# A change to a kernel

A Trainium2 kernel in raw Bass. Each change is traced through the code before it is run; then its result is given, and at the end why.

## The inputs

From the reference program:

~~~python
kernel_name = 'mk_macaron_d1_jaxref_r4_401141'
_drawn_inputs = setup_inputs
def setup_inputs(seed: int=0):
    np.random.seed(seed)
    _w = jnp.asarray
    def _L0_attn_setup():
        import jax, jax.numpy as jnp
        import numpy as np
        B, L, D, H = (2, 512, 256, 16)
        d = D // H
        key = jax.random.key(seed)
        ks = jax.random.split(key, 6)
        X = jax.random.normal(ks[0], (B, L, D), dtype=jnp.float32)
        scale = 0.02
        Wq = scale * jax.random.normal(ks[1], (D, D), dtype=jnp.float32)
        Wk = scale * jax.random.normal(ks[2], (D, D), dtype=jnp.float32)
        Wv = scale * jax.random.normal(ks[3], (D, D), dtype=jnp.float32)
        Wc = scale * jax.random.normal(ks[4], (D, D), dtype=jnp.float32)
        Ltri = scale * jax.random.normal(ks[5], (H, d, d), dtype=jnp.float32)
        return {'X': X, 'Wq': Wq, 'Wk': Wk, 'Wv': Wv, 'Wc': Wc, 'Ltri': Ltri}
    _L0_attn_in = _L0_attn_setup()
    def _L0_ffn_setup():
        import math
        import jax, jax.numpy as jnp
        import numpy as np
        TOP_K = 2
        CAP_FACTOR = 1.25
        CLAMP = 10000.0
        key = jax.random.key(seed)
        k1, k2, k3, k4, k5 = jax.random.split(key, 5)
        B, S, D, F, E = (4, 512, 256, 1024, 8)
        std = 0.02
        return {'x': jax.random.normal(k1, (B, S, D), dtype=jnp.float32), 'Wr': jax.random.normal(k2, (D, E), dtype=jnp.float32) * std, 'W1': jax.random.normal(k3, (E, D, F), dtype=jnp.float32) * std, 'W3': jax.random.normal(k4, (E, D, F), dtype=jnp.float32) * std, 'W2': jax.random.normal(k5, (E, F, D), dtype=jnp.float32) * std}
    _L0_ffn_in = _L0_ffn_setup()
    _d = {'L0_attn_X': _L0_attn_in['X'], 'L0_attn_Wq': _L0_attn_in['Wq'], 'L0_attn_Wk': _L0_attn_in['Wk'], 'L0_attn_Wv': _L0_attn_in['Wv'], 'L0_attn_Wc': _L0_attn_in['Wc'], 'L0_attn_Ltri': _L0_attn_in['Ltri'], 'L0_ffn_Wr': _L0_ffn_in['Wr'], 'L0_ffn_W1': _L0_ffn_in['W1'], 'L0_ffn_W3': _L0_ffn_in['W3'], 'L0_ffn_W2': _L0_ffn_in['W2']}
    _x0 = _d['L0_attn_X']
    _d['L0_attn_X'] = jax.random.normal(jax.random.fold_in(jax.random.key(seed), 1), (4, 2048, 256), dtype=_x0.dtype)
    del _x0
    return _d
def setup_inputs(seed=0):
    import zlib
    import numpy as np
    out = dict(_drawn_inputs(seed))
    spreads = {}
    factors = {'L0_attn_Wq': 3.036,
     'L0_attn_Wk': 2.973,
     'L0_attn_Wv': 3.026,
     'L0_attn_Wc': 2.998,
     'L0_attn_Ltri': 4.086,
     'L0_ffn_Wr': 12.063,
     'L0_ffn_W1': 3.937,
     'L0_ffn_W3': 3.898,
     'L0_ffn_W2': 3.884}
    for name, (base, spread) in spreads.items():
        noise = np.random.default_rng([zlib.crc32(name.encode()), seed]).standard_normal(out[name].shape)
        drawn = base * np.exp(spread * noise) if base else spread * noise
        out[name] = jnp.asarray(drawn.astype(out[name].dtype))
    for name, factor in factors.items():
        out[name] = (out[name] * factor).astype(out[name].dtype)
    return out
~~~

## The kernel

This version passes the check below. Parts that the changes do not touch are left out, as marked.

~~~python
from contextlib import ExitStack
import concourse.bass as bass
from concourse import mybir
F32 = mybir.dt.float32
F32R = mybir.dt.float32r
BF16 = mybir.dt.bfloat16
I32 = mybir.dt.int32
U32 = mybir.dt.uint32
ALU = mybir.AluOpType
ACT = mybir.ActivationFunctionType
AX_X = mybir.AxisListType.X
P = 128
T = 4 * 2048
D = 256
KD = D // P
E = 8
TOPK = 2
F = 1024
KF = F // P
CAP = -(-T * TOPK * 5 // (4 * E))
# ... lines 21 to 23 left out
NC = 4
GT = NC * P
G = T // GT
GB = 2048 // GT
TS = 256
# ... lines 29 to 34 left out
PIECE = WCOLS // PIECES
NR = 8
GR = T // (NR * P)
ROWS = T + TS
# ... lines 39 to 44 left out
def wait(eng, sem, value):
    if isinstance(value, int) and value <= 0:
        return
    eng.wait_ge(sem, value)
def wait_alone(eng, sem, value, passed):
    eng.wait_ge(sem, value)
    eng.sem_inc(passed, 1)
def mm3(pe, out, a, b, first, last):
    pe.matmul(out, a[0], b[0], start=first, stop=False)
    pe.matmul(out, a[0], b[1], start=False, stop=False)
    return pe.matmul(out, a[1], b[0], start=False, stop=last)
# ... lines 56 to 62 left out
    def sem(self, name):
        return self.ctx.enter_context(self.nc.semaphore(self.prefix + name))
# ... lines 65 to 77 left out
class Norm:
# ... lines 79 to 86 left out
    def deviation(self, dve, src):
        for c in range(self.n):
            dve.bn_stats(self.stats[:, c, :], src(c))
        dve.drain()
        for c in range(self.n):
            dve.bn_aggr(self.mv[:, c, :], self.stats[:, c, :])
        dve.drain()
# ... lines 94 to 103 stand in the diff
        ins.then_inc(done, 1)
    def run(self, dve, src, dst, done):
        self.deviation(dve, src)
        for c in range(self.n):
            ins = dve.tensor_scalar(dst[:, c, :], src(c), self.mv[:, c, 0:1], self.rstd[:, c:c + 1],
                                    ALU.subtract, ALU.mult)
        ins.then_inc(done, 1)
class Router:
    def __init__(self, m, k, n, turn_banks, lg_bank, rank_bank, table, bufs, xnT=None, at=0):
# ... lines 113 to 119 left out
        self.idx = m.sb("r_idx", [P, n, TOPK])
        self.oh = m.sb("r_oh", [P, n, TOPK, E])
# ... lines 122 to 125 left out
        self.prob = m.sb("r_prob", [P, n, TOPK])
        self.pos = m.sb("r_pos", [P, n, E])
        self.ohpos = m.sb("r_ohpos", [P, n, TOPK, E])
        self.slotf = m.sb("r_slotf", [P, n, TOPK])
        self.slot = m.sb("r_slot", [P, n, TOPK], I32)
        self.row = m.sb("r_row", [P, n, TOPK], I32)
        self.col = m.sb("r_col", [P, n, TOPK], I32)
        self.rank = m.sb("r_rank", [P, n, TOPK])
        self.drop = m.sb("r_drop", [P, n, TOPK])
        self.at = m.sb("r_at", [P, n, TOPK])
        self.entry = [m.sb(f"r_entry{b}", [P, n, TOPK, 2]) for b in range(bufs)]
        self.entry_at = [m.sb(f"r_entry_at{b}", [P, n, TOPK], I32) for b in range(bufs)]
# ... lines 138 to 140 left out
        self.xn_ready = m.sem("r_xn_ready")
# ... lines 142 to 146 left out
        self.chosen_ready = m.sem("r_chosen_ready")
        self.rank_made = m.sem("r_rank_made")
        self.rank_read = m.sem("r_rank_read")
        self.entry_ready = m.sem("r_entry_ready")
        self.entered = [m.sem(f"r_entered{b}") for b in range(bufs)]
# ... lines 152 to 157 left out
    def transposes(self, pe, g, xn):
        pe.wait_ge(self.xn_ready, g + 1)
        for b in range(self.n // 2):
# ... lines 161 to 163 left out
            for c in range(2):
                for h in range(KD):
                    at = (h * 2 + c) * P
                    ins = pe.transpose(bank[:, at:at + P], xn[:, 2 * b + c, h * P:(h + 1) * P], self.k.ident[:])
            ins.then_inc(self.turned, 1)
    def keep_xnT(self, act, g):
        for b in range(self.n // 2):
            act.wait_ge(self.turned, self.n // 2 * g + b + 1)
            bank = self.turn_banks[b % len(self.turn_banks)]
            act.activation(self.xnT[:, :, b * 2 * P:(b + 1) * 2 * P],
                           bank[:].rearrange("p (h t) -> p h t", h=KD), ACT.Copy).then_inc(self.xnT_ready, 1)
    def logits(self, pe, g):
        pe.wait_ge(self.xnT_ready, self.n // 2 * (g + 1))
        for c in range(self.n):
            at = self.LG_AT + c * E
            for h in range(KD):
                ins = pe.matmul(self.lg_bank[:, at:at + E], self.xnT[:, h, c * P:(c + 1) * P], self.k.wr[:, h, :],
                                start=(h == 0), stop=(h == KD - 1))
        ins.then_inc(self.lg_made, 1)
    def choose(self, dve, g):
# ... lines 184 to 195 left out
        dve.tensor_copy(self.idx[:], self.topi[:, :, 0:TOPK])
        dve.drain()
        dve.tensor_tensor(self.oh[:], self.k.expert[:].unsqueeze(1).unsqueeze(1).broadcast_to([P, n, TOPK, E]),
                          self.idx[:].unsqueeze(3).broadcast_to([P, n, TOPK, E]), ALU.is_equal)
        dve.drain()
        dve.tensor_tensor(self.chosen[:], self.oh[:, :, 0, :], self.oh[:, :, 1, :],
                          ALU.add).then_inc(self.chosen_ready, 1)
# ... lines 203 to 207 left out
    def ranks(self, pe, g):
        n, out = self.n, self.rank_out()
        pe.wait_ge(self.chosen_ready, g + 1)
        pe.wait_ge(self.seen_ready, g + 1)
        pe.matmul(out, self.k.before[:], self.chosen[:], start=True, stop=False)
        for c in range(1, n):
            pe.matmul(out[:, c:n, :], self.k.ones[:],
                      self.chosen[:, c - 1:c, :].broadcast_to([P, n - c, E]), start=False, stop=False)
# ... lines 216 to 222 stand in the diff
        dve.tensor_reduce(self.more[:], self.chosen[:].rearrange("p c e -> p e c"), AX_X, ALU.add)
        dve.drain()
        dve.tensor_tensor(self.seen[:], self.seen[:], self.more[:], ALU.add).then_inc(self.seen_ready, 1)
        dve.tensor_tensor(self.ohpos[:], self.oh[:], self.pos[:].unsqueeze(2).broadcast_to([P, n, TOPK, E]), ALU.mult)
        dve.wait_ge(self.exp_ready, g + 1)
        dve.tensor_scalar(self.den[:], self.exp[:], 1.0, 1e-12, ALU.add, ALU.add)
        dve.drain()
# ... lines 230 to 235 stand in the diff
        dve.drain()
        dve.tensor_scalar(self.row[:], self.slot[:], P - 1, None, ALU.bitwise_and)
        dve.tensor_scalar(self.col[:], self.slot[:], P.bit_length() - 1, None, ALU.logical_shift_right)
        dve.tensor_scalar(self.drop[:], self.rank[:], float(CAP), DROPPED, ALU.is_ge, ALU.mult)
        dve.drain()
        dve.scalar_tensor_tensor(self.at[:], self.row[:], float(SCOLS), self.col[:], ALU.mult, ALU.add)
        wait(dve, self.entered[b], entered)
        token = self.k.token[:].rearrange("p (g c) -> p g c", c=n)
        token = token[:, g] if isinstance(g, int) else token[:, bass.ds(g, 1)].rearrange("p o c -> p (o c)")
        dve.tensor_copy(entry[:, :, :, 0].bitcast(I32), token.unsqueeze(2).broadcast_to([P, n, TOPK]))
        dve.tensor_scalar(entry[:, :, :, 1], self.prob[:], 0.5, None, ALU.mult)
        dve.drain()
        dve.tensor_tensor(entry_at[:], self.at[:], self.drop[:], ALU.add).then_inc(self.entry_ready, 1)
    def enter(self, pool, g, b):
        wait_alone(pool, self.entry_ready, g + 1, self.k.passed)
        for c in range(self.n):
            for j in range(TOPK):
                pool.indirect_dma_start(
                    self.table, bass.IndirectOffsetOnAxis(ap=self.entry_at[b][:, c, j:j + 1], axis=0),
                    self.entry[b][:, c, j, :], None,
                    bounds_check=SLOTS - 1, oob_is_err=False).then_inc(self.entered[b], 16)
    def count(self, pe, groups):
        pe.wait_ge(self.seen_ready, groups + 1)
        pe.wait_ge(self.rank_read, groups)
# ... lines 260 to 277 left out
class Setup:
# ... lines 279 to 304 left out
    def make_masks(self, pool):
# ... lines 306 to 312 left out
        pool.iota(k.later_i[:], pattern=[[0, G // GB], [1, GB]], base=0, channel_multiplier=0)
# ... lines 314 to 356 left out
    def high_parts(self, act):
        k = self.k
        act.wait_ge(self.loads, 16 * 6)
        act.activation(k.wqk[0][:], self.raw_qk[:], ACT.Copy).then_inc(self.split, 1)
        act.activation(k.wvk[0][:], self.raw_vk[:], ACT.Copy).then_inc(self.split, 1)
        act.wait_ge(self.bbd_made, 1)
        act.activation(self.bbd[:], self.pb[:, 0:KD * P].rearrange("p (a n) -> p a n", a=KD),
                       ACT.Copy).then_inc(self.bbd_ready, 1)
        act.wait_ge(self.fold_made, 1)
        act.activation(k.fold[0][:], self.pm[:].rearrange("p (a n) -> p a n", a=KD), ACT.Copy).then_inc(self.split, 1)
    def fold_heads(self, pe):
        pe.wait_ge(self.tri_ready, KD)
        for a in range(KD):
            ins = pe.matmul(self.pb[:, a * P:(a + 1) * P], self.lbd[:, a, :], self.lbd[:, a, :], start=True, stop=True)
        ins.then_inc(self.bbd_made, 1)
        pe.wait_ge(self.bbd_ready, 1)
        for a in range(KD):
            ins = pe.matmul(self.pm[:, a * D:(a + 1) * D], self.bbd[:, a, :], self.wc[:, a, :], start=True, stop=True)
        ins.then_inc(self.fold_made, 1)
def piece(t, q):
    return t[:, q * PIECE:(q + 1) * PIECE]
def load_expert(sp, w, e, raw, raw_loaded, n):
    w1, w3, w2 = w
    pick = (lambda t: t[e]) if isinstance(e, int) else (lambda t: t[bass.ds(e, 1)].rearrange("o a b -> (o a) b"))
    for q in range(PIECES):
        wait(sp, raw_loaded[q % 2], 16 * (PIECES // 2 * n + q // 2))
        if q * PIECE < W2AT:
            kk, col = divmod(q * PIECE, 2 * F)
            src = pick(w1 if col < F else w3)[kk * P:(kk + 1) * P, col % F:col % F + PIECE]
            dst = piece(raw, q)
        else:
            row = (q * PIECE - W2AT) // D * P
            src = pick(w2)[row:row + PIECE // D * P, :].rearrange("(k p) d -> p k d", p=P)
            dst = piece(raw, q).rearrange("p (k d) -> p k d", d=D)
        sp.dma_start(dst, src).then_inc(raw_loaded[q % 2], 16)
# ... lines 392 to 397 left out
def route_phase(nc, k, attention, x_in, xn_out, x1_out, out, tables, w, slot_a, raw, raw_loaded, tiles_out):
    ntile, first_tile = tiles_out
    with ExitStack() as ctx:
        m = Memory(nc, ctx, "r1_")
        xin = [m.sb(f"xin{s}", [P, NR, D]) for s in range(2)]
        xn = [m.sb(f"xn{s}", [P, NR, D]) for s in range(2)]
        zeros = m.sb("zeros", [P, D])
        unfilled = m.sb("unfilled", [P, SCOLS, 2])
        turn_banks = [m.ps(f"turn{i}") for i in range(4)]
# ... lines 407 to 417 left out
        def group(t, g):
            return t[g] if isinstance(g, int) else t[bass.ds(g, 1)].rearrange("o p c d -> p (o c) d")
# ... lines 420 to 425 left out
        with nc.Block() as block:
            @block.sync
            def _(sp):
                def load(g, s):
                    sp.dma_start(xin[s][:], group(x_g, g)).then_inc(x_loaded[s], 16)
                def next_load(i, s):
                    sp.wait_ge(r.xn_ready, 2 * i + s + 1)
                    sp.wait_ge(x_copied[s], 16 * i + 16)
                    load(2 * i + s + 2, s)
                load(0, 0)
                su.load_router(sp)
                load(1, 1)
                su.load(sp)
                for s in range(2):
                    next_load(0, s)
                load_expert(sp, w, 0, raw, raw_loaded, 0)
                with sp.Fori(1, GR // 2 - 1) as i:
                    for s in range(2):
                        next_load(i, s)
                sp.wait_ge(w_low, 1)
                load_expert(sp, w, 1, raw, raw_loaded, 1)
                wait_raw(sp, raw_loaded, 1)
            @block.scalar
            def _(act):
# ... lines 450 to 456 left out
                def step(g, s, i):
                    act.wait_ge(x_loaded[s], 16 * i + 16)
                    act.dma_start(group(x1_g, g), xin[s][:]).then_inc(x_copied[s], 16)
                    r.keep_xnT(act, g)
                    act.dma_start(group(xn_g, g), xn[s][:]).then_inc(xn_stored[s], 16)
# ... lines 462 to 466 left out
                act.activation(slot_a[0][:], raw[:], ACT.Copy).then_inc(w_high, 1)
# ... lines 468 to 472 left out
            def _(dve):
                def ln(g, s, i):
                    dve.wait_ge(x_loaded[s], 16 * (i + 1))
                    wait(dve, xn_stored[s], 16 * i)
                    norm.run(dve, lambda c: xin[s][:, c, :], xn[s], r.xn_ready)
                def step(g, s, i, last=False):
                    r.choose(dve, g)
                    r.place(dve, g, s, 16 * NR * TOPK * i)
                    if not last:
# ... lines 482 to 499 left out
                step(GR - 2, 0, GR // 2 - 1, last=True)
                step(GR - 1, 1, GR // 2 - 1, last=True)
# ... lines 502 to 505 left out
            def _(pool):
# ... lines 507 to 509 left out
                for s in range(2):
                    pool.wait_ge(r.entered[s], 16 * NR * TOPK * (GR // 2))
            @block.tensor
            def _(pe):
                def step(g, s, i):
                    r.transposes(pe, g, xn[s])
                    wait(pe, r.chosen_ready, g)
                    r.logits(pe, g)
                    wait(pe, r.rank_read, g)
# ... lines 519 to 528 left out
def expert_phase(nc, k, name, xn, acc, table, w, slot_a, raw, raw_loaded, tiles, loaded):
    ntile, first_tile = tiles
    with ExitStack() as ctx:
# ... lines 532 to 549 left out
        psy = m.ctx.enter_context(nc.psum_tensor(name + "psy", [P, 2, 512], F32))
# ... lines 551 to 581 left out
        with nc.Block() as block:
            @block.sync
            def _(sp):
                sp.dma_start(entries[:].rearrange("p n s c -> p (n s c)"),
                             table.rearrange("(p n) c -> p (n c)", p=P)).then_inc(entries_loaded, 16)
                if loaded > 2:
                    load_expert(sp, w, 1, raw, raw_loaded, loaded - 1)
                with sp.Fori(0, E - 2) as e:
                    sp.wait_ge(w_low, PIECES * (e + 2))
                    load_expert(sp, w, e + 2, raw, raw_loaded, e + loaded)
                sp.wait_ge(w_low, PIECES * E)
                load_expert(sp, w, 0, raw, raw_loaded, loaded + E - 2)
                wait_raw(sp, raw_loaded, loaded + E - 2)
            @block.gpsimd
            def _(pool):
                def gather():
                    for sub in range(2):
                        pool.indirect_dma_start(
                            xrow[:, sub, :], None, xn,
# ... lines 601 to 612 left out
                def add_last(g):
                    pool.wait_ge(y_added, 32 * g + 32)
                    wait_alone(pool, held, g + 1, k.passed)
                    pool.tensor_copy(y_weight[:], held_weight[:])
                    pool.tensor_copy(y_token[:], held_token[:]).then_inc(y_meta, 1)
                def tile(e, s, t, g):
                    at = bass.ds(e * TPE + t, 1)
                    wait_alone(pool, x_turned, g + 1, k.passed)
                    pool.tensor_copy(token[:], entries[:, at, :, 0].rearrange("p o s -> p (o s)").bitcast(I32)
                                     ).then_inc(token_ready, 1)
                    wait_alone(pool, token_ready, g + 1, k.passed)
                    gather()
                    add_last(g)
                    wait_alone(pool, y_meta, g + 1, k.passed)
                    hold(at)
                    wait_alone(pool, y_kept, g + 1, k.passed)
# ... lines 629 to 634 left out
                wait_alone(pool, held, 1, k.passed)
# ... lines 636 to 639 left out
                wait_alone(pool, x_turned, n + 1, k.passed)
                gather()
                add_last(n)
                wait_alone(pool, y_meta, n + 1, k.passed)
                wait_alone(pool, y_kept, n + 1, k.passed)
                add()
                wait_alone(pool, y_added, 32 * n + 64, k.passed)
                wait_alone(pool, x_loaded, 32 * n + 32, k.passed)
            @block.tensor
            def _(pe):
                pe.nop().then_inc(x_turned, 1)
                pe.nop().then_inc(y_made, 1)
                def turn(n_loaded):
                    pe.wait_ge(x_loaded, n_loaded)
                    for half in range(KD):
                        for sub in range(2):
                            at = half * TS + sub * P
                            ins = pe.transpose(psx[:, at:at + P], xrow[:, sub, half * P:(half + 1) * P], k.ident[:])
                    ins.then_inc(x_turned, 1)
                def tile(e, s, t, g):
# ... lines 660 to 668 left out
                    for j in range(FJ):
                        pe.wait_ge(hid_ready, 4 * g + j + 1)
                        for fi in range(2):
                            f = 2 * j + fi
                            for ps, base in ((ps1[j % 2], 0), (ps3[j % 2], F)):
                                for kk in range(KD):
                                    ins = mm3(pe, ps[:, fi * TS:(fi + 1) * TS], wt(kk * 2 * F + base + f * P),
                                              (xT[0][:, kk, :], xT[1][:, kk, :]), kk == 0, kk == KD - 1)
                        ins.then_inc(h_made, 1)
                    turn(32 * g + 64)
                    pe.wait_ge(y_kept, g + 1)
                    for j in range(FJ):
                        pe.wait_ge(h_ready, 4 * g + j + 1)
                        for fi in range(2):
                            f = 2 * j + fi
                            for sub in range(2):
                                at = f * TS + sub * P
                                ins = mm3(pe, psy[:, sub, 0:D], (h[0][:, at:at + P], h[1][:, at:at + P]), w2t(f),
                                          f == 0, f == KF - 1)
                    ins.then_inc(y_made, 1)
                turn(32)
# ... lines 690 to 693 left out
            def _(act):
                def high_w(e, s, q):
                    wait_raw(act, raw_loaded, e + loaded - 1, q)
                    act.activation(piece(slots[1 - s][0], q), piece(raw, q), ACT.Copy).then_inc(w_high, 1)
                def high_x(n):
                    act.wait_ge(x_turned, n)
                    act.activation(xT[0][:], psx[:].rearrange("p (k t) -> p k t", k=KD), ACT.Copy).then_inc(x_high, 1)
                def tile(e, s, t, g):
                    if first_of(t):
                        act.wait_ge(y_made, g + 1)
                    for j in range(FJ):
# ... lines 705 to 708 left out
                        act.activation(h[0][:, j * 512:(j + 1) * 512], hid[:, j % 2, :], ACT.Copy).then_inc(h_high, 1)
# ... lines 710 to 718 left out
                    for sub in range(2):
                        ins = act.activation(yrow[:, sub, :], psy[:, sub, 0:D], ACT.Copy, scale=y_weight[:, sub:sub + 1])
                    ins.then_inc(y_kept, 1)
# ... lines 722 to 727 left out
            def _(dve):
# ... lines 729 to 734 left out
                def low_x(n):
                    dve.wait_ge(x_high, n)
                    dve.tensor_tensor(xT[1][:], psx[:].rearrange("p (k t) -> p k t", k=KD), xT[0][:].bitcast(F32),
                                      ALU.subtract).then_inc(x_ready, 1)
                def tile(e, s, t, g):
# ... lines 740 to 750 left out
                    low_x(g + 2)
# ... lines 752 to 754 left out
                low_x(1)
                experts(dve, tile)
def middle_phase(nc, k, x1_in, xn_out, x2_out, table, tiles_out):
    ntile, first_tile = tiles_out
    with ExitStack() as ctx:
        m = Memory(nc, ctx, "mi_")
        x1 = m.sb("x1", [P, 2, NC, D])
        shared = m.sb("xn", [P, NC * D])
        xn = shared[:].rearrange("p (c d) -> p c d", c=NC)
        xT = [m.sb("xT_hi", [P, KD, GT], F32R), m.sb("xT_lo", [P, KD, GT], F32R)]
        qT = m.sb("qT", [P, KD, GT])
        qkT = [m.sb("qkT_hi", [P, 2 * KD, GT], F32R), m.sb("qkT_lo", [P, 2 * KD, GT], F32R)]
# ... lines 767 to 771 left out
        update = m.sb("update", [P, KD, P])
        yT = [m.sb("yT_hi", [P, KD, P], F32R), m.sb("yT_lo", [P, KD, P], F32R)]
        xn2 = m.sb("xn2", [P, NC, D])
        sc = [m.ps("sc0"), m.ps("sc1")]
        wide = [m.ps("wide0"), m.ps("wide1")]
        vk, yt, kv, op = m.ps("vk"), m.ps("yt"), m.ps("kv"), m.ps("op")
        norm1, norm2 = Norm(m, "n1", NC), Norm(m, "n2", NC)
        r = Router(m, k, NC, wide, op, op, table, 2, xnT=shared[:].rearrange("p (h t) -> p h t", h=KD), at=D)
        x_loaded = m.sem("x_loaded")
        norm1_ready = m.sem("norm1_ready")
        xn_ready = m.sem("xn_ready")
        norm2_ready = m.sem("norm2_ready")
        turned = m.sem("turned")
# ... lines 785 to 790 stand in the diff
        vk_made = m.sem("vk_made")
        vk_kept = m.sem("vk_kept")
        sc_made = m.sem("sc_made")
        prob_ready = m.sem("prob_ready")
        kv_made = m.sem("kv_made")
        state_ready = m.sem("state_ready")
# ... lines 797 to 801 left out
        x2_ready = m.sem("x2_ready")
        x2_stored = m.sem("x2_stored")
        xn2_stored = m.sem("xn2_stored")
        vzero = m.sem("vzero")
        x1_g, x2_g, xn_g = (t[0:T, :].rearrange("(g c p) d -> g p c d", p=P, c=NC) for t in (x1_in, x2_out, xn_out))
        def group(t, g):
            return t[g] if isinstance(g, int) else t[bass.ds(g, 1)].rearrange("o p c d -> p (o c) d")
        def rounds(eng, step):
            step(0, 0, True, False)
            step(1, 1, False, False)
            with eng.Fori(1, G // 2 - 1) as i:
                for s in range(2):
                    step(2 * i + s, s, False, False)
            step(G - 2, 0, False, False)
            step(G - 1, 1, False, True)
        with nc.Block() as block:
            @block.sync
            def _(sp):
                def load(g, s):
                    sp.dma_start(x1[:, s], group(x1_g, g)).then_inc(x_loaded, 16)
# ... lines 822 to 840 stand in the diff
            @block.gpsimd
            def _(pool):
                def set_out(g, c):
                    wait(pool, sc_made, 4 * (NC * g + c - 1))
                    for half in range(KD):
                        pool.wait_ge(qk_high, 2 * KD * g + half + 1)
                        pool.wait_ge(qk_low, 2 * KD * g + half + 1)
                        for part in range(2):
                            ins = pool.tensor_tensor(
                                qx[c % 2][part][:, half],
                                qkT[part][:, half, c * P:(c + 1) * P].bitcast(F32).unsqueeze(1).broadcast_to([P, HH, P]),
                                k.heads[:].unsqueeze(2).broadcast_to([P, HH, P]), ALU.mult)
                        ins.then_inc(qx_ready, 1)
                def step(g, s, first, last):
                    for c in range(1, NC):
# ... lines 856 to 858 left out
                    if not last:
# ... lines 860 to 864 left out
                r.enter(pool, G - 2, 0)
                r.enter(pool, G - 1, 1)
                for s in range(2):
                    pool.wait_ge(r.entered[s], 16 * NC * TOPK * (G // 2))
            @block.tensor
            def _(pe):
                def turn(g):
                    pe.wait_ge(xn_ready, g + 1)
                    for b in range(2):
                        for c in range(2):
                            for h in range(KD):
                                at = (h * 2 + c) * P
                                ins = pe.transpose(wide[b][:, at:at + P], xn[:, 2 * b + c, h * P:(h + 1) * P], k.ident[:])
                        ins.then_inc(turned, 1)
                def project_qk(g):
# ... lines 880 to 887 stand in the diff
                                      (xT[0][:, kk, :], xT[1][:, kk, :]), kk == 0, kk == KD - 1)
                        ins.then_inc(qk_made, 1)
                def project_vk(g, c):
                    wait(pe, vk_kept, 2 * (NC * g + c))
                    rows = slice(c * P, (c + 1) * P)
                    for kk in range(KD):
# ... lines 894 to 901 stand in the diff
                            pe.wait_ge(qk_low, 2 * KD * g + KD + half + 1)
                        if q % 2 == 0:
                            pe.wait_ge(qx_ready, KD * (NC * g + c) + half + 1)
                        wait(pe, prob_ready, u - 1)
                        heads = slice((q % 2) * 4, (q % 2) * 4 + 4)
                        mm3(pe, sc[q % 2][:], [t[:, KD + half, c * P:(c + 1) * P] for t in qkT],
                            [t[:, half, heads, :] for t in qx[c % 2]], True, True).then_inc(sc_made, 1)
# ... lines 909 to 911 left out
                def update_state(g, c):
                    pe.wait_ge(vk_kept, 2 * (NC * g + c + 1))
                    wait(pe, state_ready, NC * g + c)
                    for half in range(KD):
                        ins = pe.matmul(kv[:, half * P:(half + 1) * P], kt[c % 2][:, half * P:(half + 1) * P],
                                        vdiag(c, half), start=True, stop=True)
                    ins.then_inc(kv_made, 1)
                def attend_state(g, c):
                    wait(pe, state_ready, NC * g + c)
                    if c == 0:
                        pe.wait_ge(fresh, g + 1)
                    wait(pe, y_ready, NC * g + c)
                    for half in range(KD):
                        pe.matmul(yt[:, half * P:(half + 1) * P], state[c % 2][:, half, :],
                                  qT[:, half, c * P:(c + 1) * P], start=(half == 0), stop=False)
                def attend_chunk(g, c):
                    for half in range(KD):
                        out = yt[:, half * P:(half + 1) * P]
                        for hh in range(HH):
# ... lines 931 to 933 left out
                            ins = pe.matmul(out, vpad[c % 2][:, h * P:(h + 1) * P], prob[c % 2][:, h, :],
                                            start=False, stop=(h == H - 1))
                        ins.then_inc(y_made, 1)
                def project_out(g, c):
                    pe.wait_ge(y_ready, NC * g + c + 1)
                    wait(pe, x2_ready, NC * g + c)
                    for half in range(KD):
                        ins = mm3(pe, op[:, 0:D], (yT[0][:, half, :], yT[1][:, half, :]),
                                  (k.fold[0][:, half, :], k.fold[1][:, half, :]), half == 0, half == KD - 1)
# ... lines 943 to 949 stand in the diff
                            pe.wait_ge(x2_ready, NC * g + c)
                            if c == 2:
# ... lines 952 to 978 stand in the diff
                r.ranks(pe, G - 1)
                r.count(pe, G)
            @block.scalar
            def _(act):
                def keep_vk(g, c):
                    act.wait_ge(vk_made, NC * g + c + 1)
                    wait(act, y_made, KD * (NC * g + c - 1))
                    dst = vpad[c % 2]
                    for half in range(KD):
                        at = half * HH * P
                        ins = act.activation(
                            dst[:, at:at + HH * VSTEP].rearrange("p (h x) -> p h x", x=VSTEP)[:, :, 0:HD],
                            vk[:, half * P:(half + 1) * P].rearrange("p (h e) -> p h e", e=HD), ACT.Copy)
                    ins.then_inc(vk_kept, 1)
                    act.activation(kt[c % 2][:], vk[:, D:2 * D], ACT.Copy).then_inc(vk_kept, 1)
                def high_x(g):
                    for b in range(2):
                        act.wait_ge(turned, 2 * g + b + 1)
                        act.activation(xT[0][:, :, b * 2 * P:(b + 1) * 2 * P],
                                       wide[b][:].rearrange("p (h t) -> p h t", h=KD), ACT.Copy).then_inc(x_high, 1)
# ... lines 999 to 1015 stand in the diff
                        if not last and c == 2:
                            wait(act, r.lg_made, g)
                            norm_x1(g + 1, 1 - s)
                        if not last and c == 3:
                            high_qk(g + 1)
                        act.wait_ge(y_made, KD * (NC * g + c + 1))
                        wait(act, o_made, NC * g + c)
                        act.activation(yT[0][:], yt[:, 0:KD * P].rearrange("p (a t) -> p a t", a=KD),
                                       ACT.Copy).then_inc(y_high, 1)
                        if not first and c == 1:
                            r.keep_xnT(act, g - 1)
                        if not first and c == 2:
                            r.weigh(act, g - 1)
                        if c < NC - 1:
                            keep_vk(g, c + 1)
                        if not first and c == 0:
                            norm_x2(g - 1, 1 - s)
                        if not last and c == 2:
                            high_x(g + 1)
                norm_x1(0, 0)
                high_x(0)
                high_qk(0)
                act.wait_ge(vzero, 2)
                rounds(act, step)
                norm_x2(G - 1, 1)
                r.keep_xnT(act, G - 1)
# ... lines 1042 to 1050 stand in the diff
                                          k.causal[:].unsqueeze(1).broadcast_to([P, 4, P]), ALU.mult).then_inc(prob_ready, 1)
                def advance(g, c):
                    dve.wait_ge(kv_made, NC * g + c + 1)
                    dve.tensor_tensor(update[:], kv[:, 0:KD * P].rearrange("p (a t) -> p a t", a=KD),
                                      k.same_head[:].unsqueeze(1).broadcast_to([P, KD, P]), ALU.mult)
                    dve.drain()
                    wait(dve, y_made, KD * (NC * g + c))
                    dve.tensor_tensor(state[(c + 1) % 2][:], state[c % 2][:], update[:], ALU.add).then_inc(state_ready, 1)
                def low_y(g, c):
                    dve.wait_ge(y_high, NC * g + c + 1)
                    dve.tensor_tensor(yT[1][:], yt[:, 0:KD * P].rearrange("p (a t) -> p a t", a=KD),
                                      yT[0][:].bitcast(F32), ALU.subtract).then_inc(y_ready, 1)
                def add_out(g, s, c):
                    dve.wait_ge(o_made, NC * g + c + 1)
                    dve.tensor_tensor(x1[:, s, c, :], op[:, 0:D], x1[:, s, c, :], ALU.add).then_inc(x2_ready, 1)
                def low_x(g):
                    for b in range(2):
                        dve.wait_ge(x_high, 2 * g + b + 1)
# ... lines 1069 to 1116 stand in the diff
                    for s in range(2):
# ... lines 1118 to 1126 stand in the diff
        self.wr_dram = wr_dram
        self.ident = m.sb("ident", [P, P])
        self.before = m.sb("before", [P, P], BF16)
        self.ones = m.sb("ones", [P, P], BF16)
        self.causal = m.sb("causal", [P, P])
        self.heads = m.sb("heads", [P, HH])
# ... lines 1133 to 1135 left out
        self.later_i = m.sb("later_i", [P, G // GB, GB], I32)
# ... lines 1137 to 1140 left out
        self.later = m.sb("later", [P, G])
        self.passed = m.sem("passed")
# ... lines 1143 to 1146 left out
def macaron(nc, x, wqT, wkT, wvT, wcT, ltriT, wr, w1, w3, w2, out):
    xn = nc.dram_tensor("normed_rows", (ROWS, D), F32).ap()
    x1 = nc.dram_tensor("x1", (ROWS, D), F32).ap()
    tables = [nc.dram_tensor(f"table{i}", (SLOTS, 2), F32).ap() for i in range(2)]
    weights = (w1, w3, w2)
    with ExitStack() as ctx:
# ... lines 1153 to 1156 left out
        tiles = [(m.sb(f"ntile{i}", [P, E], I32), m.sb(f"first{i}", [P, E + 1], I32)) for i in range(2)]
        attention = dict(wqT=wqT, wkT=wkT, wvT=wvT, wcT=wcT, ltriT=ltriT, wr=wr)
        with ExitStack() as early:
            raw = early.enter_context(nc.sbuf_tensor("raw1", [P, WCOLS], F32))
            route_phase(nc, k, attention, x, xn, x1, out, tables, weights, slot_a, raw, raw_loaded, tiles[0])
            expert_phase(nc, k, "e1_", xn, x1, tables[0], weights, slot_a, raw, raw_loaded, tiles[0], 2)
        middle_phase(nc, k, x1, xn, out, tables[1], tiles[1])
        with ExitStack() as late:
            raw = late.enter_context(nc.sbuf_tensor("raw2", [P, WCOLS], F32))
            expert_phase(nc, k, "e2_", xn, out, tables[1], weights, slot_a, raw, raw_loaded, tiles[1], 2 + E)
# ... lines 1167 to 1188 left out
~~~

## The check

Each version is built for the chip and then run in the instruction-level simulator with its race detector on. The run must end, and the outputs must be finite and agree with the reference within bounds. A version can fail by a data race, a semaphore race, a deadlock, NaN or inf, wrong values, a read of memory that it has not written, or a refusal by the build. The simulator fills memory that was never written with NaN and refuses most reads of bytes that still belong to an earlier tile. The race detector takes semaphore waits and drains, with what follows from them, as order. Queue order serves between TensorE's matmuls and transposes, except in the row-tile case below; on another engine it does not order a compute instruction's write after an earlier compute instruction's read, whatever the distance. It also counts as data races, when nothing orders them, two engines on one PSUM bank and 32-partition quadrant, reads included; two matmuls from different row tiles of one tiling mode into one bank and quadrant; and two Pool instructions in which different Q7 cores both read or both write the same 16 partitions, the cores being counted from each operand's start partition. A wait on an engine's compute instruction covers its earlier compute instructions. Most reads of SBUF or PSUM bytes last written under another tensor's name are refused, padding included.

## Change 1, to the kernel above

~~~diff
--- before.py
+++ after.py
@@ -94,10 +94,10 @@
         dve.tensor_scalar(self.var[:], self.mv[:, :, 1], EPS, None, ALU.add)
         dve.drain()
         inverse_root(dve, self.rstd[:], self.seed[:], self.var[:])
-    def measure(self, dve, src, done):
+    def moments(self, dve, src, done):
         self.deviation(dve, src)
         dve.scalar_tensor_tensor(self.shift[:], self.mv[:, :, 0], -1.0, self.rstd[:], ALU.mult, ALU.mult).then_inc(done, 1)
-    def apply(self, act, src, dst, done):
+    def scaled(self, act, src, dst, done):
         for c in range(self.n):
             ins = act.activation(dst[:, c, :], src(c), ACT.Identity, scale=self.rstd[:, c:c + 1],
                                  bias=self.shift[:, c:c + 1])
@@ -216,7 +216,10 @@
         pe.matmul(out, self.k.ones[:], self.seen[:].unsqueeze(1).broadcast_to([P, n, E]),
                   start=False, stop=True).then_inc(self.rank_made, 1)
     def place(self, dve, g, b, entered):
-        n, entry, entry_at = self.n, self.entry[b], self.entry_at[b]
+        self.place_first(dve, g)
+        self.place_rest(dve, g, b, entered)
+    def place_first(self, dve, g):
+        n = self.n
         dve.wait_ge(self.rank_made, g + 1)
         dve.tensor_tensor(self.pos[:], self.rank_out(),
                           self.k.region[:].unsqueeze(1).broadcast_to([P, n, E]), ALU.add).then_inc(self.rank_read, 1)
@@ -230,6 +233,8 @@
         dve.tensor_reduce(self.slotf[:], self.ohpos[:], AX_X, ALU.add)
         dve.reciprocal(self.prob[:, :, 0], self.den[:])
         dve.drain()
+    def place_rest(self, dve, g, b, entered):
+        n, entry, entry_at = self.n, self.entry[b], self.entry_at[b]
         dve.tensor_copy(self.slot[:], self.slotf[:])
         dve.scalar_tensor_tensor(self.rank[:], self.idx[:], -float(CAP), self.slotf[:], ALU.mult, ALU.add)
         dve.tensor_tensor(self.prob[:, :, 1], self.exp[:], self.prob[:, :, 0], ALU.mult)
@@ -785,6 +790,7 @@
         x_high = m.sem("x_high")
         xT_ready = m.sem("xT_ready")
         qk_made = m.sem("qk_made")
+        q_kept = m.sem("q_kept")
         qk_high = m.sem("qk_high")
         qk_low = m.sem("qk_low")
         qx_ready = m.sem("qx_ready")
@@ -822,19 +828,24 @@
                 def store_xn2(g):
                     wait_alone(sp, r.xn_ready, g + 1, k.passed)
                     sp.dma_start(group(xn_g, g), xn2[:]).then_inc(xn2_stored, 16)
+                def store_x2(g, s):
+                    wait_alone(sp, x2_ready, NC * g + NC, k.passed)
+                    sp.dma_start(group(x2_g, g), x1[:, s]).then_inc(x2_stored, 16)
                 def step(g, s, first, last):
                     if not first:
-                        store_xn2(g - 1)
+                        store_x2(g - 1, 1 - s)
                     if not last:
                         if first:
                             wait_alone(sp, norm1_ready, 1, k.passed)
                         else:
+                            wait_alone(sp, r.xn_ready, g, k.passed)
                             wait_alone(sp, x2_stored, 16 * g, k.passed)
                         load(g + 1, 1 - s)
-                    wait_alone(sp, x2_ready, NC * g + NC, k.passed)
-                    sp.dma_start(group(x2_g, g), x1[:, s]).then_inc(x2_stored, 16)
+                    if not first:
+                        store_xn2(g - 1)
                 load(0, 0)
                 rounds(sp, step)
+                store_x2(G - 1, 1)
                 store_xn2(G - 1)
                 sp.wait_ge(x2_stored, 16 * G)
                 sp.wait_ge(xn2_stored, 16 * G)
@@ -880,8 +891,7 @@
                     pe.wait_ge(xT_ready, 2 * g + 2)
                     for n in range(2 * KD):
                         if n >= 2:
-                            pe.wait_ge(qk_high, 2 * KD * g + n - 1)
-                            pe.wait_ge(qk_low, 2 * KD * g + n - 1)
+                            pe.wait_ge(q_kept, KD * g + n - 1)
                         for kk in range(KD):
                             cols = slice(n * P, (n + 1) * P)
                             ins = mm3(pe, wide[n % 2][:], (k.wqk[0][:, kk, cols], k.wqk[1][:, kk, cols]),
@@ -894,8 +904,8 @@
                         ins = mm3(pe, vk[:], (xT[0][:, kk, rows], xT[1][:, kk, rows]),
                                   (k.wvk[0][:, kk, :], k.wvk[1][:, kk, :]), kk == 0, kk == KD - 1)
                     ins.then_inc(vk_made, 1)
-                def scores(g, c):
-                    for q in range(4):
+                def scores(g, c, quarters):
+                    for q in quarters:
                         half, u = q // 2, 16 * g + 4 * c + q
                         if c == 0 and q % 2 == 0:
                             pe.wait_ge(qk_high, 2 * KD * g + KD + half + 1)
@@ -943,7 +953,10 @@
                     ins.then_inc(o_made, 1)
                 def step(g, s, first, last):
                     project_vk(g, 0)
-                    scores(g, 0)
+                    scores(g, 0, (0, 1))
+                    if not first:
+                        project_out(g - 1, 3)
+                    scores(g, 0, (2, 3))
                     for c in range(NC):
                         update_state(g, c)
                         if not first and c >= 2:
@@ -952,27 +965,33 @@
                                 r.logits(pe, g - 1)
                             else:
                                 r.ranks(pe, g - 1)
+                        if c == 0:
+                            pe.wait_ge(q_kept, KD * (g + 1))
                         attend_state(g, c)
                         if not last and c == 3:
                             project_qk(g + 1)
                         attend_chunk(g, c)
                         if not first and c == 1:
-                            pe.wait_ge(qk_high, 2 * KD * (g + 1))
                             pe.wait_ge(qk_low, 2 * KD * (g + 1))
                             r.transposes(pe, g - 1, xn2)
                         if c < NC - 1:
                             project_vk(g, c + 1)
-                            scores(g, c + 1)
-                        if not first and c == 2:
-                            pe.wait_ge(r.chosen_ready, g)
-                        if not first and c == 3:
-                            pe.wait_ge(r.rank_read, g)
-                        project_out(g, c)
-                        if not last and c == 2:
-                            turn(g + 1)
+                            scores(g, c + 1, (0, 1))
+                            if c < 2:
+                                project_out(g, c)
+                            elif not last:
+                                turn(g + 1)
+                            scores(g, c + 1, (2, 3))
+                        if c == 2:
+                            if not first:
+                                pe.wait_ge(r.chosen_ready, g)
+                            project_out(g, c)
+                    if not first:
+                        pe.wait_ge(r.rank_read, g)
                 turn(0)
                 project_qk(0)
                 rounds(pe, step)
+                project_out(G - 1, 3)
                 r.transposes(pe, G - 1, xn2)
                 pe.wait_ge(x2_ready, NC * G)
                 r.logits(pe, G - 1)
@@ -999,17 +1018,19 @@
                 def high_qk(g):
                     for n in range(2 * KD):
                         act.wait_ge(qk_made, 2 * KD * g + n + 1)
-                        ins = act.activation(qkT[0][:, n, :], wide[n % 2][:], ACT.Copy)
                         if n < KD:
-                            ins = act.activation(qT[:, n, :], wide[n % 2][:], ACT.Copy)
-                        ins.then_inc(qk_high, 1)
+                            act.activation(qT[:, n, :], wide[n % 2][:], ACT.Copy).then_inc(q_kept, 1)
+                            act.wait_ge(q_kept, KD * g + n + 1)
+                            act.activation(qkT[0][:, n, :], qT[:, n, :], ACT.Copy).then_inc(qk_high, 1)
+                        else:
+                            act.activation(qkT[0][:, n, :], wide[n % 2][:], ACT.Copy).then_inc(qk_high, 1)
                 def norm_x1(g, s):
                     act.wait_ge(norm1_ready, g + 1)
-                    norm1.apply(act, lambda c: x1[:, s, c, :], xn, xn_ready)
+                    norm1.scaled(act, lambda c: x1[:, s, c, :], xn, xn_ready)
                 def norm_x2(g, s):
                     act.wait_ge(norm2_ready, g + 1)
                     wait(act, xn2_stored, 16 * g)
-                    norm2.apply(act, lambda c: x1[:, s, c, :], xn2, r.xn_ready)
+                    norm2.scaled(act, lambda c: x1[:, s, c, :], xn2, r.xn_ready)
                 def step(g, s, first, last):
                     keep_vk(g, 0)
                     for c in range(NC):
@@ -1042,9 +1063,9 @@
                 r.weigh(act, G - 1)
             @block.vector
             def _(dve):
-                def mask(g, c):
+                def mask(g, c, quarters):
                     wait(dve, y_made, KD * (NC * g + c - 1))
-                    for q in range(4):
+                    for q in quarters:
                         dve.wait_ge(sc_made, 16 * g + 4 * c + q + 1)
                         dve.tensor_tensor(prob[c % 2][:, 4 * q:4 * q + 4, :],
                                           sc[q % 2][:].rearrange("p (h t) -> p h t", h=4),
@@ -1069,48 +1090,54 @@
                         cols = slice(b * 2 * P, (b + 1) * 2 * P)
                         dve.tensor_tensor(xT[1][:, :, cols], wide[b][:].rearrange("p (h t) -> p h t", h=KD),
                                           xT[0][:, :, cols].bitcast(F32), ALU.subtract).then_inc(xT_ready, 1)
-                def low_qk(g):
-                    for n in range(2 * KD):
+                def low_qk(g, parts):
+                    for n in parts:
                         dve.wait_ge(qk_high, 2 * KD * g + n + 1)
-                        dve.tensor_tensor(qkT[1][:, n, :], wide[n % 2][:], qkT[0][:, n, :].bitcast(F32),
+                        dve.tensor_tensor(qkT[1][:, n, :], qT[:, n, :] if n < KD else wide[n % 2][:], qkT[0][:, n, :].bitcast(F32),
                                           ALU.subtract).then_inc(qk_low, 1)
-                def measure_x1(g, s):
+                def moments_x1(g, s):
                     dve.wait_ge(x_loaded, 16 * g + 16)
                     wait(dve, xn_ready, g)
-                    norm1.measure(dve, lambda c: x1[:, s, c, :], norm1_ready)
-                def measure_x2(g, s):
+                    norm1.moments(dve, lambda c: x1[:, s, c, :], norm1_ready)
+                def moments_x2(g, s):
                     dve.wait_ge(x2_ready, NC * g + NC)
                     wait(dve, r.xn_ready, g)
-                    norm2.measure(dve, lambda c: x1[:, s, c, :], norm2_ready)
-                def place(g, s, i):
-                    r.place(dve, g, s, 16 * NC * TOPK * i)
+                    norm2.moments(dve, lambda c: x1[:, s, c, :], norm2_ready)
                 def step(g, s, first, last, i):
                     at = slice(g, g + 1) if isinstance(g, int) else bass.ds(g, 1)
                     dve.tensor_scalar(state[0][:], state[0][:], k.later[:, at], None, ALU.mult).then_inc(fresh, 1)
-                    mask(g, 0)
+                    mask(g, 0, range(4))
+                    if not first:
+                        add_out(g - 1, 1 - s, 3)
                     for c in range(NC):
                         advance(g, c)
                         if not first and c == 0:
-                            measure_x2(g - 1, 1 - s)
+                            moments_x2(g - 1, 1 - s)
                         if not last and c == 1:
-                            measure_x1(g + 1, 1 - s)
+                            moments_x1(g + 1, 1 - s)
                         if not first and c == 2:
                             r.choose(dve, g - 1)
-                        if not last and c == 3:
-                            low_qk(g + 1)
-                        if not first and c == 3:
-                            place(g - 1, 1 - s, i - 1 + s)
+                        if c == 3:
+                            if not last:
+                                low_qk(g + 1, (0,))
+                            if not first:
+                                r.place_first(dve, g - 1)
+                            if not last:
+                                low_qk(g + 1, (1, 2, 3))
+                            if not first:
+                                r.place_rest(dve, g - 1, 1 - s, 16 * NC * TOPK * (i - 1 + s))
                         low_y(g, c)
                         if c < NC - 1:
-                            mask(g, c + 1)
-                        add_out(g, s, c)
-                        if not last and c == 2:
-                            low_x(g + 1)
+                            mask(g, c + 1, (0, 1))
+                            if not last and c == 2:
+                                low_x(g + 1)
+                            mask(g, c + 1, (2, 3))
+                            add_out(g, s, c)
                 dve.memset(state[0][:], 0.0)
                 r.start(dve)
-                measure_x1(0, 0)
+                moments_x1(0, 0)
                 low_x(0)
-                low_qk(0)
+                low_qk(0, range(2 * KD))
                 step(0, 0, True, False, 0)
                 step(1, 1, False, False, 0)
                 with dve.Fori(1, G // 2 - 1) as i:
@@ -1118,9 +1145,11 @@
                         step(2 * i + s, s, False, False, i)
                 step(G - 2, 0, False, False, G // 2 - 1)
                 step(G - 1, 1, False, True, G // 2 - 1)
-                measure_x2(G - 1, 1)
+                add_out(G - 1, 1, 3)
+                moments_x2(G - 1, 1)
                 r.choose(dve, G - 1)
-                place(G - 1, 1, G // 2 - 1)
+                r.place_first(dve, G - 1)
+                r.place_rest(dve, G - 1, 1, 16 * NC * TOPK * (G // 2 - 1))
                 r.tiles(dve, ntile, first_tile)
 class Constants:
     def __init__(self, m, wr_dram):
~~~

### Trace

1. Hunks, in diff order.
- `Norm.measure`/`apply` become `moments`/`scaled`.
- `place` is split into `place_first` and `place_rest`.
- New semaphore `q_kept`.
- Sync: `store_x2(g-1)` moves to step g, before `load(g+1)`. A wait on `r.xn_ready` is added, and `store_xn2` follows the load.
- PE `project_qk`: the waits on `qk_high`/`qk_low` become `q_kept`.
- `scores` takes quarters. `project_out(g,3)` moves into step g+1, `turn` moves between score halves, and waits move with them.
- ACT `high_qk`: for n < 2, `wide` goes to `qT`, then `qT` goes to `qkT[0]`.
- DVE: `mask` and `low_qk` take ranges, `low_qk` reads `qT` for n < 2, and `add_out(g,3)` moves to step g+1.

2. Renames and the split. The printed callers are `norm1.scaled`, `norm2.scaled` and the two `moments` calls; the route phase uses `norm.run`, and `place` still exists. `place_first` ends with `dve.drain()`, so `slotf` and `prob[:, :, 0]` are settled before `place_rest` reads them. `entry` and `entry_at` are defined in the half that uses them.

3. `q_kept` counts. ACT increments it KD = 2 times per group. For g = 0, n = 2 waits 1 and n = 3 waits 2. For g = 5, these are 11 and 12; for g = 15, 31 and 32. So PE overwrites `wide[0]` only after ACT copied n = 0 out, and `wide[1]` likewise. Could DVE still be reading that bank? `low_qk` takes `qT[:, n, :] if n < KD`, so it does not touch `wide` for those n.

4. New readers of `qT`. ACT waits `q_kept, KD * g + n + 1` on its own increment before reading it. DVE waits `qk_high`, which follows. PE waits `q_kept, KD * (g + 1)` before `attend_state(g,0)`. Operands are legal: ACT SBUF to SBUF, and DVE two SBUF inputs, both at partition 0.
Overwrite for g+1: ACT waits `qk_made` from `project_qk(g+1)`, issued after `attend_state(g,3)` on PE. `scores(g,0)` earlier waited `qk_low` 4g+3, covering DVE's reads of n = 0 and 1. ACT's old reads are covered by `qk_high` in the same place.

5. Other users of `wide`. `transposes(g-1)` drops its `qk_high` wait, but `qk_low` at 4(g+1) follows `qk_high` for n = 3. `turn(g+1)` at c = 2 comes after `logits(g-1)`, whose `xnT_ready` wait covers ACT's read of the transposes. In step 0 there is no `logits`; there `scores(0,0)` waits `qk_low` 3 and 4, so the last `project_qk(0)` readers are done. `project_qk(g+1)` waits `xT_ready` 2(g+1)+2, after `low_x`.
`xT` reuse: `project_vk(g,3)` is issued before `turn(g+1)`, so `turned` covers its reads.

6. Bank `op`. Sequence in step g: `project_out(g-1,3)`, `project_out(g,0)`, `(g,1)`, `logits(g-1)`, `project_out(g,2)`, `ranks(g-1)`. Waits are, in order: `x2_ready` 4g-1 (plus `rank_read` g-1 at the end of step g-1), 4g, 4g+1, 4g+2, then `chosen_ready` g with 4g+2, then 4g+3. With g = 1 these values are 3, 4, 5, 6, 6, 7. Every DVE read precedes the next PE write. At the end, `project_out(15,3)` follows `rank_read` 15, and `logits(15)` waits `x2_ready` 64. The body of `weigh` is left out; its place relative to `chosen_ready` is unchanged.

7. `yT` and `yt`. ACT waits `o_made` 4g before writing `yT[0]` for (g,0). The deferred `project_out(g-1,3)` gives the 4g-th `o_made`, and PE issues it before `attend_chunk(g,0)`, so neither a race nor a cycle appears. `attend_state(g,0)` waits `y_ready` 4g.

8. `x1` and sync. Step 1: store group 0 after `x2_ready` 4, wait `r.xn_ready` 1 (`norm_x2(0)` has read `x1[0]`), wait `x2_stored` 16, load group 2 into slot 0. `moments_x2` is earlier in the `norm2_ready` chain. `x_loaded` never has two loads in flight: `x2_ready` 4g follows `moments_x1(g)`. In the last step two x2 stores may overlap, but the final wait is the full 16 * G.

9. Deadlock in a middle step? DVE `mask(g,0)` needs all four scores. PE's `project_out(g-1,3)` between them needs only `y_ready` 4g and `x2_ready` 4g-1, both from step g-1. DVE `moments_x1(g+1)` at c = 1 needs the load, hence `norm_x2(g-1)`. ACT does that at c = 0 after `keep_vk(g,1)`, which needs PE past `attend_chunk(g,0)`; DVE had already issued `moments_x2`.
At c = 2, `low_x` sits after `mask(0,1)`. It needs `turn`, which PE issues after `scores(0,1)`, and ACT's `high_x`. Of the masks, PE's scores 2 and 3 need only `mask` 0 and 1.
At c = 3, `place_first` needs `ranks`, issued before `project_qk`, and `exp_ready` from `weigh` at c = 2. No cycle.

10. What did DVE's removed wait in `add_out(g,3)` order? It covered `low_y(g,3)` and earlier before `state[0]` was rescaled. In steps 1 to 15 the drains of `place_first` and `place_rest` lie between `advance(g,3)` and the next rescale. Step 0 has no `place`. So `state[0]`, written by `advance(0,3)`, is read and rewritten in step 1 with four `low_qk` and one `low_y` between, and no drain or covering wait.
Is this a write after a read? DVE's previous read of `state[0]`, in `advance(0,2)`, is closed by the drain in `advance(0,3)`; PE's, in `attend_state(0,2)`, by its wait on `y_made` 6. What is left is a same-engine read after write and, the rescale being in place, a write after write. The Trainium skill, in VectorE: DVE Perf Modes, reports stale reads between consecutive DVE ops, removed by one intervening op. Here there are five, so the value should be settled; the detector's view is the residual risk.

11. DVE's `update` reuse is ordered by `kv_made`, which follows the prior `state_ready`. `prob` reuse keeps its `y_made` wait for both halves, since each `mask` call repeats it. `qkT` reuse: PE's `qx_ready` waits in `scores(g,3)` cover Pool's reads before `project_qk(g+1)`.

12. Forecast: no certain fault is found, so a pass is expected. The riskiest new access is DVE's and ACT's reading of `qT`, closed by `act.wait_ge(q_kept, KD * g + n + 1)` and the `qk_low` waits in `scores`. The step 0 to 1 `state[0]` order leaves some doubt toward a data race.

Verdict before the run: it passes the check (chance of passing: 80 in 100).

### Result

The version failed with a data race.

~~~text
RaceCondition: Single-core race (core 0)
READ(mi_state0) without proper synchronization with prior op WRITE(mi_state0) which is DVE instruction #1407, but this READ is only synchronized with DVE instructions through #1406.
Prior Instruction I-6632 : DVE TensorTensor wait:S[mi_y_made]>=6 out=[dt.float32@mi_state0_set:[[256, 128], [1, 256]]] in=[dt.float32@mi_state1_set:[[256, 128], [1, 256]], dt.float32@mi_update_set:[[256, 128], [1, 256]]] op=AluOpType.add  update:S[mi_state_ready]++1
Current Instruction I-6643 : DVE TensorScalarPtr out=[dt.float32@mi_state0_set:[[256, 128], [1, 256]]] in=[dt.float32@mi_state0_set:[[256, 128], [1, 256]], dt.float32@c_later_set+1:[[16, 128], [1, 1]]] op0=AluOpType.mult reverse0=False op1=AluOpType.bypass reverse1=False apply_transpose=False is_tensor_scalar_addr=False is_scalar_tensor_tensor=False is_tensor_tensor_scan=False negate_second_output=False  update:S[mi_fresh]++1
~~~

## Trying a fix

Step 10 found this fault: DVE #1407 (I-6632, `mi_y_made` 6) is the `state[0]` write in `advance(0,3)`; I-6643 is step 1's rescale, synchronized only through #1406. A wait on #1407's own `state_ready` increment, directly before the rescale, supplies the order in every step.

~~~diff
--- before.py
+++ after.py
@@ -1106,4 +1106,5 @@
                 def step(g, s, first, last, i):
                     at = slice(g, g + 1) if isinstance(g, int) else bass.ds(g, 1)
+                    wait(dve, state_ready, NC * g)
                     dve.tensor_scalar(state[0][:], state[0][:], k.later[:, at], None, ALU.mult).then_inc(fresh, 1)
                     mask(g, 0, range(4))
~~~

`advance` raises `state_ready` NC times per group, so step g waits for exactly the last update of group g-1; in step 1 the count is 4, raised by #1407. Step 0 skips the wait, and `moments_x1(0, 0)` drains after the memset. DVE waits only on its own earlier instruction, so no cycle arises. The remaining doubt is a later fault that this early stop hid, in the moved `project_out` or the new `qT` readers. Chance of passing: 88 in 100.

The patched version passed the check.

The run confirms that a wait on `state_ready` before the rescale clears the race and that no second fault hid behind it; the patched version was not run on a chip. It cures the fault and gives up no part of the change. "in every step" is too wide: `wait` skips the count 0 in step 0, where no update precedes. In steps 2 to 15 the placement drains already gave the order. The printed lines show no other place to mend.

## Why change 1 failed

The deciding rule comes from the check: only waits and drains, with what follows from them, order two DVE instructions.

Before the change, `add_out(0, s, 3)` stood between the write and the rescale. It waited `o_made` 4, which PE gives after `y_ready` 4, and DVE's `low_y(0,3)` gives that after the write.

On the chip, VectorE: DVE Perf Modes measured stale reads between consecutive DVE ops, removed by one intervening op. Here five intervene, so that measurement does not predict a stale read. It is a measurement, not a guarantee: the same page of the Trainium skill says that AWS's compiler treats a read after a write on one engine as needing a semaphore.

The trace in hindsight. Step 10 went wrong in its close. It found the place, the missing wait, the missing drain in step 0 and the five intervening ops. It then wrote "so the value should be settled; the detector's view is the residual risk" and let a chip measurement answer a question about the check.

The check's text had already decided it. The waits left in `low_qk` and `low_y` lead back through ACT to PE, which had waited at most `state_ready` 3, from `advance(0,2)`, so none reaches the fourth. The step itself had written "no drain or covering wait", which by the check's text is a race.

Step 12 then named the `qT` reads as the riskiest access, though their waits close them, and forecast a pass. The recounted numbers in steps 3, 5, 6 and 8 hold: `q_kept` 11, 12, 31, 32; `qk_low` 3 and 4; `x2_ready` 3 to 7 and 64. The trace named no second fault, and the patched version showed none.

To carry over. When a VectorE instruction with a cross-engine wait is moved behind another, trace which earlier VectorE reads and writes that wait covered, especially in the first trip where optional drains are absent. Under this check, intervening VectorE instructions do not replace a wait or drain.
